# A change to a kernel

A Trainium2 kernel in raw Bass. Each change is traced through the code before it is run; then its result is given, and at the end why.

## The inputs

The reference program's inputs, by name, type and shape:

~~~text
x: float32 [64, 128, 512]
adj: float32 [128, 128]
L0_gnn_bias: float32 [128]
L1_gnn_bias: float32 [512]
L2_gnn_bias: float32 [512]
L3_gnn_W_lang: float32 [512, 512]
L3_gnn_W_grav: float32 [512, 512]
L3_gnn_W_V: float32 [512, 512]
L3_gnn_W_O: float32 [512, 512]
L3_gnn_gate_logit: float32 []
L3_gnn_log_sigma: float32 []
~~~

## The kernel

This version passes the check below. Parts that the changes do not touch are left out, as marked.

~~~python
import concourse.bass as bass
from concourse import mybir
from contextlib import ExitStack
F32 = mybir.dt.float32
F16 = mybir.dt.float16
ALU = mybir.AluOpType
ACT = mybir.ActivationFunctionType
AX = mybir.AxisListType
def gnn_kernel(nc, x, adj, bias0, bias1, bias2, w_lang, w_grav, w_v, w_o, gate_logit, log_sigma, out):
    NB, L, N = x.shape
    P = 128
    assert L == P
    T = N // P
    G = 4
    NG = NB // G
# ... lines 16 to 21 left out
    XN_SCALE = 2.0 ** 8
    ADJ_SCALE = 2.0 ** 10
    W1_SCALE = 2.0 ** 8
    XW_SCALE = 2.0 ** 6
# ... lines 26 to 30 left out
    with ctx:
        ctx.enter_context(nc.allow_non_contiguous_dma(reason="biases of one element per partition"))
        def sb(name, shape, dt):
            return ctx.enter_context(nc.sbuf_tensor(name, shape, dt))
        def sem(name):
            return ctx.enter_context(nc.semaphore(name))
        bank = [ctx.enter_context(nc.psum_tensor(f"bank{i}", [P, N], F32)) for i in range(8)]
        ident = sb("ident", [P, P], F32)
        ones = sb("ones", [P, P], F32)
# ... lines 40 to 42 left out
        adj_off = sb("adj_off", [P, P], F32)
        adj_s = sb("adj_s", [P, P], F32)
        adj_hi = sb("adj_hi", [P, P], F16)
        adj_lo = sb("adj_lo", [P, P], F16)
# ... lines 47 to 63 left out
        x_hi = sb("x_hi", [P, G, N], F16)
        x_lo = sb("x_lo", [P, G, N], F16)
        xw_hi = sb("xw_hi", [P, 2, N], F16)
        xw_lo = sb("xw_lo", [P, 2, N], F16)
        t_sb = sb("t_sb", [P, G, N], F32)
        y_f = sb("y_f", [P, G, N], F32)
        y_hi = sb("y_hi", [P, G, N], F16)
        y_lo = sb("y_lo", [P, G, N], F16)
        h_two = [sb("h_sb0", [P, G, N], F32), sb("h_sb1", [P, G, N], F32)]
# ... lines 73 to 83 left out
        expo = sb("expo", [P, N], F32)
        a_g = sb("a_g", [P, N], F32)
# ... lines 86 to 88 left out
        k_g = sb("k_g", [P, N], F32)
# ... lines 90 to 98 left out
        rstd = sb("rstd", [P, 5, G], F32)
        nmr = sb("nmr", [P, 4, G], F32)
# ... lines 101 to 105 left out
        coef = sb("coef", [P, 2, G], F32)
        xa = [x_in, xb]
        sqr = t_sb
        xn_f = y_f
        xn_hi, xn_lo = y_hi, y_lo
        ss = sb("ss", [P, G * T], F32)
        ssm = sb("ssm", [P, G * T], F32)
        rs = sb("rs", [P, 5, G * T], F32)
        s_sb = h_two[0]
        work = t3
        a_sb = o_sb
        w_stage = [y_f, t_sb, xb, x_in]
        wot = yt_hi[:, :, :, :].rearrange("p a t n -> p (a t n)").bitcast(F32).rearrange(
            "p (t n) -> p t n", t=T)
        prod_f = yt_lo[:, :, :, :].rearrange("p a t n -> p (a t n)").bitcast(F32).rearrange(
            "p (t n) -> p t n", t=T)
# ... lines 122 to 127 stand in the diff
        xa_in = [sem("xa_in0"), sem("xa_in1")]
        squared = sem("squared")
        x_turned = sem("x_turned")
        ss_done = sem("ss_done")
        rs_link = sem("rs_link")
        rs_sqrt = sem("rs_sqrt")
        rb_done = sem("rb_done")
        xn_done = sem("xn_done")
        xnhi_done = sem("xnhi_done")
        xnlo_done = sem("xnlo_done")
        sim_done = sem("sim_done")
        w_in = sem("w_in")
        s_copied = sem("s_copied")
        s_turned = sem("s_turned")
        s_mirrored = sem("s_mirrored")
# ... lines 143 to 165 left out
        xwhi_done = sem("xwhi_done")
        xwlo_done = sem("xwlo_done")
# ... lines 168 to 170 left out
        dve_link = sem("dve_link")
# ... lines 172 to 174 left out
        norm_ready = sem("norm_ready")
        yhi_done = sem("yhi_done")
        yf_done = sem("yf_done")
        ylo_done = sem("ylo_done")
        h_done = sem("h_done")
# ... lines 180 to 186 left out
        gram_done = sem("gram_done")
        sq_ready = sem("sq_ready")
        pe_bc = sem("pe_bc")
        dist_done = sem("dist_done")
        exp_done = sem("exp_done")
        ag_done = sem("ag_done")
        cg_ready = sem("cg_ready")
        cl_ready = sem("cl_ready")
        kg_done = sem("kg_done")
        k_done = sem("k_done")
        t3_done = sem("t3_done")
        st3_done = sem("st3_done")
        o_done = sem("o_done")
        out_sent = sem("out_sent")
        pool_link = sem("pool_link")
        RS_LINKS, DG_LINKS = 6, 9
# ... lines 203 to 209 stand in the diff
        GRAM_BANK = bank[6]
        BC_BANK = bank[7]
        MIX_N, WIDE_N, TR_N = 3 * G, 2 * T + 2 * G, T + 1
        mix_of = lambda layer, g, b: MIX_N * g + G * layer + b
        GRAV, LANG = 0, 1
        yt_of = lambda which, g, j: WIDE_N * g + T * which + j
        u_of = lambda g, b: WIDE_N * g + 2 * T + b
        ku_of = lambda g, b: WIDE_N * g + 2 * T + G + b
        def stages_before(i):
            if isinstance(i, int):
                return min(i, NG), max(i - 1, 0), max(i - 2, 0)
            return i, i - 1, i - 2
        def r_of(i, what):
            order = ["ln0", "ln3", "ln1", "lang", "ln2"]
            if isinstance(i, int):
                fronts, backs, tails = stages_before(i)
                here = {"ln0": i < NG, "ln1": i < NG, "ln2": i < NG, "lang": 1 <= i <= NG, "ln3": i >= 2}
                return 3 * fronts + backs + tails + [w for w in order if here[w]].index(what)
            return 5 * i - 3 + order.index(what)
        LINKS = (3 * 5, 17, 6)
        def links_before(i):
            if isinstance(i, int):
# ... lines 232 to 234 left out
        def bcast_mid(ap, n):
            return ap.rearrange("p (a m) -> p a m", a=1).to_broadcast([P, n, ap.shape[1]])
        def bcast_last(ap, m):
            return ap.rearrange("p (n a) -> p n a", a=1).to_broadcast([P, ap.shape[1], m])
        def tiles(ap):
            return ap.rearrange("p (t m) -> p t m", t=T)
        block = ctx.enter_context(nc.Block())
        @block.sync
        def _(eng):
# ... lines 244 to 254 left out
            with eng.Fori(1, NG // 2) as pair:
                for u in range(2):
                    eng.wait_ge(xn_done, (2 * pair + u - 1) * G)
                    eng.wait_ge(x_turned, (2 * pair + u - 1) * G)
                    load_xa(2 * pair + u, u)
# ... lines 260 to 281 left out
            with eng.Fori(2, NG - 1) as i:
                next_x(i + 1)
                store(i - 2)
            for g in range(NG - 3, NG):
                store(g)
            eng.wait_ge(out_sent, 16 * NG)
        @block.tensor
        def _(eng):
            def product3(dst, a_hi, a_lo, b_hi, b_lo, start, stop):
                eng.matmul(dst, a_hi, b_hi, start=start, stop=False)
                eng.matmul(dst, a_hi, b_lo, start=False, stop=False)
                return eng.matmul(dst, a_lo, b_hi, start=False, stop=stop)
            def turn_x(q, u, b, loads=0, first=False):
# ... lines 295 to 298 left out
                for t in range(T):
                    c = slice(t * P, (t + 1) * P)
                    last = eng.transpose(XT_BANK[b % 2][:, c], xa[u][:, b, c], ident[:, :])
                last.then_inc(x_turned, 1)
            def spread_norms(q, u, b, first=False):
# ... lines 304 to 307 left out
                for t in range(T):
                    c = b * T + t
                    last = eng.transpose(RB_BANK[b % 2][:, t * P:(t + 1) * P],
                                         rs[:, 3 + u, c:c + 1].to_broadcast([P, P]), ident[:, :])
                last.then_inc(rb_done, 1)
            def similarity(q, b, first=False, end=False):
                eng.wait_ge(xnlo_done, q * G + b + 1)
                eng.wait_ge(xnhi_done, q * G + b + 1)
                for t in range(T):
                    c = slice(t * P, (t + 1) * P)
                    r = slice(t * P, N)
                    last = product3(S_BANK[t][:, t * P:N], xn_hi[:, b, c], xn_lo[:, b, c],
                                    xn_hi[:, b, r], xn_lo[:, b, r], start=first, stop=end)
                last.then_inc(sim_done, 1)
# ... lines 322 to 339 left out
            with eng.Fori(0, NG // 2 - 1) as pair:
                sim_group(2 * pair + 1, 1, loads=pair + 2)
                sim_group(2 * pair + 2, 0, loads=pair + 2)
            sim_group(NG - 1, 1, end=True)
            for i in range(1, T):
                for j in range(i):
                    eng.wait_ge(s_copied, j + 1)
                    last = eng.transpose(bank[4 + i][:, j * P:(j + 1) * P], s_sb[:, j, i * P:(i + 1) * P], ident[:, :])
                last.then_inc(s_turned, 1)
            eng.wait_ge(w_in, 64)
            eng.wait_ge(s_copied, T)
            for f in range(T):
                if f >= 2:
                    eng.wait_ge(wot_done, f - 1)
                for e in range(T):
                    last = eng.transpose(bank[f % 2][:, e * P:(e + 1) * P],
                                         w_stage[3][:, f, e * P:(e + 1) * P], ident[:, :])
                last.then_inc(wot_turned, 1)
            eng.wait_ge(wot_done, T)
            k = 0
            for lhs, rhs in ((w_stage[1], w_stage[1]), (w_stage[0], w_stage[0]), (w_stage[2], wot)):
                for d in range(T):
                    if k >= 2:
                        eng.wait_ge(prod_hi, k - 1)
                    for e in range(T):
                        last = eng.matmul(bank[2 + k % 2][:, :], lhs[:, e, d * P:(d + 1) * P], rhs[:, e, :],
                                          start=(e == 0), stop=(e == T - 1))
                    last.then_inc(prod_done, 1)
                    k += 1
            eng.wait_ge(a_done, T)
            for t in range(T):
                for s in range(T):
                    last = eng.matmul(bank[4][:, t:t + 1], a_sb[:, s, t * P:(t + 1) * P], ones[:, 0:1],
                                      start=(s == 0), stop=(s == T - 1))
            last.then_inc(dg_done, 1)
            eng.wait_ge(dg_link, DG_LINKS)
            eng.wait_ge(s_mirrored, T - 1)
            for t in range(T):
                last = eng.transpose(bank[5][:, t * P:(t + 1) * P], dcol[:, 4, t:t + 1].to_broadcast([P, P]), ident[:, :])
            last.then_inc(db_done, 1)
            def xw(g, b, first=False):
# ... lines 381 to 391 stand in the diff
                if not first:
                    eng.wait_ge(mix_used, m - 1)
            def spread(g, b, first=False):
                n = G * g + b
                eng.wait_ge(xwlo_done, n + 1)
                mix_bank(mix_of(0, g, b), first)
                for t in range(T):
                    c = slice(t * P, (t + 1) * P)
                    last = product3(MIX_BANK[b % 2][:, :], xw_hi[:, b % 2, c], xw_lo[:, b % 2, c],
                                    an_hi[:, t, :], an_lo[:, t, :], start=(t == 0), stop=(t == T - 1))
                last.then_inc(pe_mix, 1)
            def mix(layer, g, b):
                eng.wait_ge(yhi_done, 2 * G * g + G * (layer - 1) + b + 1)
                eng.wait_ge(ylo_done, 2 * G * g + G * (layer - 1) + b + 1)
                mix_bank(mix_of(layer, g, b))
                product3(MIX_BANK[b % 2][:, :], w1_hi[:, :], w1_lo[:, :], y_hi[:, b, :], y_lo[:, b, :],
                         start=True, stop=True).then_inc(pe_mix, 1)
            def turn_h(g, par, j, first=False):
                if j == 0:
                    eng.wait_ge(h_done, G * (g + 1))
                if not first:
                    eng.wait_ge(tr_used, TR_N * g + j - (j > 0))
                for b in range(G):
                    last = eng.transpose(TR_BANK[j % 2][:, b * P:(b + 1) * P], h_two[par][:, b, j * P:(j + 1) * P],
                                         ident[:, :])
                last.then_inc(pe_tr, 1)
# ... lines 418 to 420 left out
            def yt(which, g, j, first=False):
# ... lines 422 to 426 left out
                for d in range(T):
                    last = product3(WIDE_BANK[j % 2][:, :], p_hi[:, d, c], p_lo[:, d, c], ht_hi[:, d, :], ht_lo[:, d, :],
                                    start=(d == 0), stop=(d == T - 1))
                last.then_inc(pe_wide, 1)
            def grams(which, g, first=False):
                eng.wait_ge(wide_used, yt_of(which, g, T - 1) + 1)
                if not first:
                    eng.wait_ge(gram_done, 2 * g + which)
                for b in range(G):
                    c = slice(b * P, (b + 1) * P)
                    for j in range(T):
                        last = product3(GRAM_BANK[:, c], yt_hi[:, which, j, c], yt_lo[:, which, j, c],
                                        ht_hi[:, j, c], ht_lo[:, j, c], start=(j == 0), stop=(j == T - 1))
                last.then_inc(pe_gram, 1)
            def u_product(g, b):
                wide_bank(u_of(g, b))
                c = slice(b * P, (b + 1) * P)
                for d in range(T):
                    last = product3(WIDE_BANK[b % 2][:, :], ht_hi[:, d, c], ht_lo[:, d, c], m_hi[:, d, :], m_lo[:, d, :],
                                    start=(d == 0), stop=(d == T - 1))
                last.then_inc(pe_wide, 1)
            def spread_column(which, g):
# ... lines 449 to 451 left out
                else:
                    eng.wait_ge(norm_ready, r_of(g + 1, "lang") + 1)
                    eng.wait_ge(dist_done, g + 1)
                for b in range(G):
                    col = (sq[:, 0, b:b + 1], rstd[:, 4, b:b + 1])[which]
                    last = eng.transpose(BC_BANK[:, b * P:(b + 1) * P], col.to_broadcast([P, P]), ident[:, :])
                last.then_inc(pe_bc, 1)
            def turn_k(g):
                eng.wait_ge(k_done, g + 1)
                for b in range(G):
                    c = slice(b * P, (b + 1) * P)
                    last = eng.transpose(TR_BANK[0][:, c], k_sb[:, c], ident[:, :])
                last.then_inc(pe_tr, 1)
            def ku(g, b):
                eng.wait_ge(tr_used, TR_N * (g + 1))
                wide_bank(ku_of(g, b))
                c = slice(b * P, (b + 1) * P)
                product3(WIDE_BANK[b % 2][:, :], kt_hi[:, c], kt_lo[:, c], u_hi[:, b, :], u_lo[:, b, :],
                         start=True, stop=True).then_inc(pe_wide, 1)
            def iteration(i, par, front=True, back=True, tail=True):
# ... lines 472 to 479 stand in the diff
                    if tail and b == 0:
                        turn_k(c)
                    if tail and b > 0:
                        ku(c, b - 1)
                    if back:
                        for j in TURNS[b]:
                            turn_h(g, 1 - par, j, first=first_back and j < 2)
                    if front and b + 2 < G:
                        xw(i, b + 2)
                if tail:
                    ku(c, G - 1)
                if back:
                    for j in range(T):
                        yt(GRAV, g, j, first=first_back and j < 2)
                if front:
                    mix(1, i, 0)
                    mix(1, i, 1)
                if back:
# ... lines 498 to 501 left out
                if back:
# ... lines 503 to 512 left out
                if back:
# ... lines 514 to 517 left out
                if back:
# ... lines 519 to 524 left out
            iteration(0, 0, back=False, tail=False)
            iteration(1, 1, tail=False)
            with eng.Fori(1, NG // 2) as pair:
                iteration(2 * pair, 0)
                iteration(2 * pair + 1, 1)
            iteration(NG, 0, front=False)
            iteration(NG + 1, 1, front=False, back=False)
        @block.scalar
        def _(eng):
# ... lines 534 to 541 left out
            def split_hi(q, b, first=False):
# ... lines 543 to 545 left out
                eng.activation(xn_hi[:, b, :], xn_f[:, b, :], ACT.Copy).then_inc(xnhi_done, 1)
# ... lines 547 to 559 left out
            with eng.Fori(1, NG - 1) as q:
                norm_group(q)
            norm_group(NG - 1, end=True)
            eng.wait_ge(sim_done, NB)
            for t in range(T):
                eng.activation(s_sb[:, t, t * P:N], S_BANK[t][:, t * P:N], ACT.Copy,
                               scale=1.0 / (XN_SCALE * XN_SCALE * NB)).then_inc(s_copied, 1)
            for i in range(1, T):
                eng.wait_ge(s_turned, i)
                eng.activation(s_sb[:, i, 0:i * P], bank[4 + i][:, 0:i * P], ACT.Copy).then_inc(s_mirrored, 1)
            for f in range(T):
                eng.wait_ge(wot_turned, f + 1)
                eng.activation(wot[:, :, f * P:(f + 1) * P], tiles(bank[f % 2][:, :]), ACT.Copy).then_inc(wot_done, 1)
            k = 0
            for dst, scale in ((pg_hi, P_SCALE), (pl_hi, P_SCALE), (m_hi, M_SCALE)):
                for d in range(T):
# ... lines 576 to 578 left out
                    eng.activation(prod_f[:, k % T, :], bank[2 + k % 2][:, :], ACT.Copy, scale=scale).then_inc(anhi_done, 1)
                    eng.activation(dst[:, d, :], bank[2 + k % 2][:, :], ACT.Copy, scale=scale).then_inc(prod_hi, 1)
                    k += 1
            eng.wait_ge(dg_link, 1)
            eng.activation(dcol[:, 1, :], dcol[:, 0, :], ACT.Sqrt).then_inc(dg_sqrt, 1)
            for t in range(T):
                eng.wait_ge(anf_done, t + 1)
                eng.activation(an_hi[:, t, :], an_f[:, t, :], ACT.Copy).then_inc(anhi_done, 1)
            eng.preload_act_table_set("natural_log_exp_and_others")
            eng.wait_ge(small_in, 96)
            eng.activation(gate[:, 2:3], gate[:, 0:1], ACT.Exp, scale=-1.0).then_inc(gate_exp, 1)
            eng.activation(gate[:, 3:4], gate[:, 1:2], ACT.Exp, scale=-2.0).then_inc(gate_exp, 1)
            def x_split(g, b, first=False):
                if b == 0:
                    eng.wait_ge(x3_in, 16 * (g + 1))
                if not first:
                    eng.wait_ge(pe_xw, G * (g - 1) + b + 1)
                eng.activation(x_hi[:, b, :], x_in[:, b, :], ACT.Copy).then_inc(xhi_done, 1)
            def xw_split(g, b, first=False):
# ... lines 598 to 604 stand in the diff
                eng.wait_ge(var_ready, k + 1)
                src = half_var[:, row, :] if row < 4 else sq_h[:, :]
                eng.activation(ln_v[:, row, :], src, ACT.Ln, scale=-2.0).then_inc(act_link, 1)
                eng.wait_ge(act_link, k + 1)
                eng.activation(r0[:, row, :], ln_v[:, row, :], ACT.Exp, scale=-0.5).then_inc(r0_ready, 1)
            def y_split(layer, i):
                eng.wait_ge(norm_ready, r_of(i, f"ln{layer}") + 1)
                for b in range(G):
                    eng.activation(y_hi[:, b, :], t_sb[:, b, :], ACT.Identity, bias=nmr[:, layer, b:b + 1],
                                   scale=rstd[:, layer, b:b + 1]).then_inc(yhi_done, 1)
            def turned_split(dst, k, j, scale):
                eng.wait_ge(pe_tr, k + 1)
                eng.activation(dst, TR_BANK[j % 2][:, :], ACT.Copy, scale=scale).then_inc(trhi_done, 1)
# ... lines 618 to 624 stand in the diff
                    xw_split(i, 0, first_front)
                    xw_split(i, 1, first_front)
                for b in range(G):
                    if tail and b == 0:
                        turned_split(kt_hi[:, :], TR_N * c + T, 0, K_SCALE)
                    if back:
                        for j in TURNS[b]:
# ... lines 632 to 637 stand in the diff
                    wide_split(yt_hi[:, GRAV, 0, :], yt_of(GRAV, g, 0), 0, 1.0 / P_SCALE)
                if front:
                    y_split(0, i)
                if back:
                    wide_split(yt_hi[:, GRAV, 1, :], yt_of(GRAV, g, 1), 1, 1.0 / P_SCALE)
                if tail:
                    root_of(i, "ln3")
                if back:
                    for j in range(2, T):
                        wide_split(yt_hi[:, GRAV, j, :], yt_of(GRAV, g, j), j, 1.0 / P_SCALE)
                if tail:
                    eng.wait_ge(norm_ready, r_of(i, "ln3") + 1)
                    if not (isinstance(i, int) and i == 2):
                        eng.wait_ge(out_sent, 16 * c)
                    for b in range(G):
                        eng.activation(o_sb[:, b, :], t3[:, b, :], ACT.Identity, bias=nmr[:, 3, b:b + 1],
                                       scale=rstd[:, 3, b:b + 1]).then_inc(o_done, 1)
                if front:
                    root_of(i, "ln1")
                if back:
                    eng.wait_ge(pe_gram, 2 * g + GRAV + 1)
                    eng.activation(gram[:, GRAV, :], GRAM_BANK[:, :], ACT.Copy, scale=-2.0).then_inc(gram_done, 1)
                    wide_split(yt_hi[:, LANG, 0, :], yt_of(LANG, g, 0), 0, 1.0 / P_SCALE)
                if front:
                    y_split(1, i)
                if back:
                    wide_split(yt_hi[:, LANG, 1, :], yt_of(LANG, g, 1), 1, 1.0 / P_SCALE)
                    wide_split(yt_hi[:, LANG, 2, :], yt_of(LANG, g, 2), 2, 1.0 / P_SCALE)
                    eng.wait_ge(dist_done, g + 1)
                    eng.activation(expo[:, :], dist[:, :], ACT.Exp, scale=gate[:, 5:6]).then_inc(exp_done, 1)
                    wide_split(yt_hi[:, LANG, 3, :], yt_of(LANG, g, 3), 3, 1.0 / P_SCALE)
                    wide_split(u_hi[:, 0, :], u_of(g, 0), 0, 1.0 / M_SCALE)
                    eng.wait_ge(pe_gram, 2 * g + LANG + 1)
                    eng.activation(gram[:, LANG, :], GRAM_BANK[:, :], ACT.Copy).then_inc(gram_done, 1)
                    root_of(i, "lang")
# ... lines 673 to 698 stand in the diff
                eng.wait_ge(squared, q * G + b + 1)
                if b == 0 and not (isinstance(q, int) and q == 0):
                    eng.wait_ge(rs_link, q * RS_LINKS)
                eng.tensor_reduce(ss[:, b * T:(b + 1) * T], tiles(sqr[:, b, :]), AX.X, ALU.add).then_inc(ss_done, 1)
            def norms(q, u, meanwhile=None):
                k = [0]
                def link(ins):
                    k[0] += 1
                    ins.then_inc(rs_link, 1)
                    if k[0] < RS_LINKS:
                        eng.wait_ge(rs_link, q * RS_LINKS + k[0])
                eng.wait_ge(ss_done, G * (q + 1))
                link(eng.tensor_scalar(ssm[:, :], ss[:, :], 1e-24, None, ALU.max))
                if meanwhile:
                    meanwhile()
# ... lines 714 to 717 left out
                link(eng.tensor_scalar(rs[:, 2, :], rs[:, 2, :], -0.5 * XN_SCALE, 1.5 * XN_SCALE, ALU.mult, ALU.add))
# ... lines 719 to 740 left out
            with eng.Fori(0, NG // 2 - 1) as pair:
                norm_group(2 * pair + 1, 1)
                norm_group(2 * pair + 2, 0)
            norm_group(NG - 1, 1, end=True)
# ... lines 745 to 758 left out
            with eng.Fori(1, TOP_ROUNDS) as r:
# ... lines 760 to 776 left out
            dg(eng.tensor_scalar(dcol[:, 0, :], bank[4][:, 0:T], 2.0 ** -110, None, ALU.max))
            dg(eng.tensor_scalar(dcol[:, 6, :], bank[4][:, 0:T], 0.0, None, ALU.is_gt))
# ... lines 779 to 782 left out
            dg(eng.tensor_scalar(dcol[:, 3, :], dcol[:, 3, :], -0.5, 1.5, ALU.mult, ALU.add))
# ... lines 784 to 789 left out
            for t in range(T):
                eng.scalar_tensor_tensor(out=an_f[:, t, :], in0=a_sb[:, t, :], scalar=dcol[:, 5, t:t + 1],
                                         in1=bank[5][:, :], op0=ALU.mult, op1=ALU.mult).then_inc(anf_done, 1)
# ... lines 793 to 795 left out
            eng.wait_ge(gate_exp, 2)
            eng.tensor_scalar(gate[:, 4:5], gate[:, 2:3], 1.0, None, ALU.add).then_inc(gate_done, 1)
            eng.tensor_scalar(gate[:, 5:6], gate[:, 3:4], -0.5, None, ALU.mult).then_inc(gate_done, 1)
            eng.wait_ge(gate_done, 2)
            eng.reciprocal(gate[:, 6:7], gate[:, 4:5]).then_inc(gate_done, 1)
            eng.wait_ge(gate_done, 3)
            eng.tensor_scalar(gate[:, 7:8], gate[:, 6:7], -1.0, 1.0, ALU.mult, ALU.add).then_inc(gate_done, 1)
            eng.wait_ge(gate_done, 4)
            def iteration(i, par, front=True, back=True, tail=True):
                g, c = i - 1, i - 2
                base = links_before(i)
                k = [0]
                def link(ins):
                    k[0] += 1
                    ins.then_inc(dve_link, 1)
# ... lines 811 to 826 stand in the diff
                def measure(layer, b):
                    eng.wait_ge(mix_used, mix_of(layer, i, b) + 1)
                    eng.bn_stats(stats[:, layer, b, :], t_sb[:, b, :]).then_inc(stat_done, 1)
                def two_sums(layer, b):
                    add_up(layer, b)
                    add_up(layer, b + 1)
                    measure(layer, b)
                    measure(layer, b + 1)
                def refine(row, what, source):
                    eng.wait_ge(r0_ready, r_of(i, what) + 1)
                    link(eng.tensor_tensor(r_t[:, row, :], r0[:, row, :], r0[:, row, :], ALU.mult))
                    link(eng.tensor_tensor(r_t[:, row, :], r_t[:, row, :], source, ALU.mult))
                    return eng.scalar_tensor_tensor(out=rstd[:, row, :], in0=r_t[:, row, :], scalar=1.5,
                                                    in1=r0[:, row, :], op0=ALU.add, op1=ALU.mult)
                def layer_norm(layer):
                    what = f"ln{layer}"
                    if layer < 3:
                        eng.wait_ge(stat_done, mix_of(layer, i, G - 1) + 1)
                    else:
                        eng.wait_ge(st3_done, G * c + G)
                    eng.memset(held[:, 1:2], 0.0)
                    for b in range(G):
                        ins = eng.bn_aggr(mv[:, layer, b, :], stats[:, layer, b, :])
                    link(ins)
                    eng.tensor_scalar(half_var[:, layer, :], mv[:, layer, :, 1], LN_EPS, -0.5, ALU.add, ALU.mult).then_inc(var_ready, 1)
                    link(refine(layer, what, half_var[:, layer, :]))
# ... lines 853 to 863 stand in the diff
                                             op0=ALU.mult, op1=ALU.subtract).then_inc(tr_used, 1)
                def wide_rest(dst, hi, k, j, scale):
                    eng.wait_ge(widehi_done, (WIDE_N - G) * g + k + 1)
                    eng.scalar_tensor_tensor(out=dst, in0=WIDE_BANK[j % 2][:, :], scalar=scale, in1=hi,
                                             op0=ALU.mult, op1=ALU.subtract).then_inc(wide_used, 1)
                def yt_rest(which, j):
                    wide_rest(yt_lo[:, which, j, :], yt_hi[:, which, j, :], T * which + j, j, 1.0 / P_SCALE)
                def u_rest(b):
                    wide_rest(u_lo[:, b, :], u_hi[:, b, :], 2 * T + b, b, 1.0 / M_SCALE)
                def squares(which):
                    eng.wait_ge(gram_done, 2 * g + which + 1)
                    link(eng.tensor_tensor(tiles(diag[:, :]), tiles(gram[:, which, :]), bcast_mid(ident[:, :], G), ALU.mult))
                    ins = eng.tensor_reduce(sq[:, which, :], tiles(diag[:, :]), AX.X, ALU.add)
                    if which == GRAV:
                        ins.then_inc(sq_ready, 1)
# ... lines 879 to 881 left out
                def last_sum(b):
                    w = ku_of(c, b)
                    eng.wait_ge(pe_wide, w + 1)
                    if not (isinstance(i, int) and i == 2):
                        eng.wait_ge(o_done, G * (c - 1) + b + 1)
                    eng.scalar_tensor_tensor(out=t3[:, b, :], in0=WIDE_BANK[b % 2][:, :], scalar=1.0 / K_SCALE,
                                             in1=h_two[par][:, b, :], op0=ALU.mult, op1=ALU.add).then_inc(wide_used, 1)
# ... lines 889 to 893 left out
                if tail:
                    eng.wait_ge(cl_ready, c + 1)
                    link(eng.tensor_tensor(tiles(k_l[:, :]), tiles(a_l[:, :]), bcast_last(coef[:, 1, :], P), ALU.mult))
                    eng.wait_ge(kg_done, c + 1)
                    eng.tensor_tensor(k_sb[:, :], k_l[:, :], k_g[:, :], ALU.add).then_inc(k_done, 1)
                for b in range(G):
                    if front:
                        add_up(0, b)
                        measure(0, b)
                    if tail and b == 0:
                        turned_rest(kt_lo[:, :], kt_hi[:, :], TR_N * c + T, 0, K_SCALE)
                    if tail and b > 0:
                        last_sum(b - 1)
                    if back:
                        for j in TURNS[b]:
                            turned_rest(ht_lo[:, j, :], ht_hi[:, j, :], TR_N * g + j, j, 1.0)
                    if front and b + 2 < G:
                        xw_rest(b + 2)
                if tail:
                    last_sum(G - 1)
                if front:
# ... lines 915 to 923 stand in the diff
                    layer_norm(3)
                if back:
                    yt_rest(GRAV, 2)
                    yt_rest(GRAV, 3)
                if front:
                    two_sums(1, 0)
                    two_sums(1, 2)
                    layer_norm(1)
# ... lines 932 to 940 stand in the diff
                    link(eng.scalar_tensor_tensor(out=diag[:, :], in0=BC_BANK[:, :], scalar=-0.5, in1=gram[:, GRAV, :],
                                                  op0=ALU.mult, op1=ALU.add))
                    link(eng.scalar_tensor_tensor(out=tiles(dist[:, :]), in0=bcast_last(sq[:, 0, :], P), scalar=-0.5,
                                                  in1=tiles(diag[:, :]), op0=ALU.mult, op1=ALU.add))
                    eng.tensor_scalar(dist[:, :], dist[:, :], 0.0, None, ALU.max).then_inc(dist_done, 1)
                    yt_rest(LANG, 2)
                    yt_rest(LANG, 3)
                    eng.wait_ge(ag_done, g + 1)
                    link(eng.tensor_reduce(deg[:, 0, :], tiles(a_g[:, :]), AX.X, ALU.add))
                    link(eng.tensor_scalar(deg_c[:, 0, :], deg[:, 0, :], NORM_EPS, None, ALU.max))
                    link(eng.reciprocal(inv_deg[:, 0, :], deg_c[:, 0, :]))
                    eng.tensor_scalar(coef[:, 0, :], inv_deg[:, 0, :], gate[:, 7:8], None, ALU.mult).then_inc(cg_ready, 1)
                    u_rest(0)
                    squares(LANG)
                    eng.tensor_scalar(sq_h[:, :], sq[:, 1, :], NORM_EPS * NORM_EPS, -0.5, ALU.max, ALU.mult).then_inc(var_ready, 1)
                    link(eng.scalar_tensor_tensor(out=tiles(a_l[:, :]), in0=tiles(gram[:, LANG, :]), scalar=0.0,
                                                  in1=bcast_mid(adj_off[:, :], G), op0=ALU.max, op1=ALU.mult))
                    link(refine(4, "lang", sq_h[:, :]))
                    eng.tensor_copy(r_t[:, 4, 0:1], rstd[:, 4, 0:1]).then_inc(norm_ready, 1)
                    if front:
                        two_sums(2, 0)
                    u_rest(1)
# ... lines 963 to 971 stand in the diff
                    link(eng.tensor_reduce(deg[:, 1, :], tiles(a_l[:, :]), AX.X, ALU.add))
                    link(eng.tensor_tensor(deg_r[:, :], deg[:, 1, :], rstd[:, 4, :], ALU.mult))
                    link(eng.tensor_scalar(deg_c[:, 1, :], deg_r[:, :], NORM_EPS, None, ALU.max))
                    link(eng.reciprocal(inv_deg[:, 1, :], deg_c[:, 1, :]))
                    eng.scalar_tensor_tensor(out=coef[:, 1, :], in0=inv_deg[:, 1, :], scalar=gate[:, 6:7],
                                             in1=rstd[:, 4, :], op0=ALU.mult, op1=ALU.mult).then_inc(cl_ready, 1)
                    u_rest(3)
                elif front:
# ... lines 980 to 988 stand in the diff
            iteration(1, 1, tail=False)
            iteration(2, 0)
            iteration(3, 1)
            with eng.Fori(2, NG // 2) as pair:
                iteration(2 * pair, 0)
                iteration(2 * pair + 1, 1)
            iteration(NG, 0, front=False)
            iteration(NG + 1, 1, front=False, back=False)
        @block.gpsimd
        def _(eng):
            eng.memset(zeros[:, :], 0.0).then_inc(const_set, 1)
            eng.memset(ones[:, :], 1.0).then_inc(const_set, 1)
            eng.wait_ge(const_set, 2)
            eng.affine_select(out=ident[:, :], in_=zeros[:, :], compare_op=ALU.not_equal, fill=1.0, base=0,
                              pattern=[[-1, P]], channel_multiplier=1).then_inc(const_set, 1)
            eng.affine_select(out=not_eye[:, :], in_=ones[:, :], compare_op=ALU.not_equal, fill=0.0, base=0,
# ... lines 1005 to 1009 left out
            with eng.Fori(0, NG) as q:
# ... lines 1011 to 1029 left out
            made(eng.tensor_tensor(adj_off[:, :], adj_sb[:, :], not_eye[:, :], ALU.mult))
            made(eng.tensor_scalar(adj_s[:, :], adj_sb[:, :], ADJ_SCALE, 0.0, ALU.mult, ALU.add))
            made(eng.tensor_copy(adj_hi[:, :], adj_s[:, :]))
            eng.tensor_tensor(adj_lo[:, :], adj_s[:, :], adj_hi[:, :], ALU.subtract).then_inc(adj_made, 1)
            made(eng.tensor_tensor(w1_f[:, :], adj_sb[:, :], adj_sb[:, :], ALU.mult))
            made(eng.tensor_tensor(w1_f[:, :], w1_f[:, :], ident[:, :], ALU.add))
            made(eng.tensor_scalar(w1_f[:, :], w1_f[:, :], W1_SCALE, 0.0, ALU.mult, ALU.add))
            made(eng.tensor_copy(w1_hi[:, :], w1_f[:, :]))
            eng.tensor_tensor(w1_lo[:, :], w1_f[:, :], w1_hi[:, :], ALU.subtract).then_inc(adj_made, 1)
            k2 = 0
            for hi, lo in ((pg_hi, pg_lo), (pl_hi, pl_lo), (m_hi, m_lo)):
                for d in range(T):
                    eng.wait_ge(prod_hi, k2 + 1)
                    eng.tensor_tensor(lo[:, d, :], prod_f[:, k2 % T, :], hi[:, d, :], ALU.subtract).then_inc(prod_lo, 1)
                    k2 += 1
            def x_rest(g, b, first=False):
                if not first:
                    eng.wait_ge(mix_used, mix_of(0, g - 1, b) + 1)
                eng.wait_ge(xhi_done, G * g + b + 1)
# ... lines 1049 to 1073 stand in the diff
            with eng.Fori(1, NG - 1) as i:
                iteration(i)
            iteration(NG - 1, prep=False)
            iteration(NG, front=False)
_INS = ['x', 'adj', 'L0_gnn_bias', 'L1_gnn_bias', 'L2_gnn_bias', 'L3_gnn_W_lang', 'L3_gnn_W_grav', 'L3_gnn_W_V',
        'L3_gnn_W_O', 'L3_gnn_gate_logit', 'L3_gnn_log_sigma']
_OUT = (64, 128, 512)
def kernel(**inputs):
    import numpy as np
    import concourse.bacc as bacc
    from concourse.bass_utils import run_bass_kernel_spmd as run
    nc = bacc.Bacc("TRN2", target_bir_lowering=False, num_devices=1)
    arrays, args = {}, []
    for name in _INS:
        a = np.asarray(inputs[name])
        if a.ndim == 0:
            a = a.reshape(1, 1)
        a = np.ascontiguousarray(a)
        arrays[f"in_{name}"] = a
        args.append(nc.dram_tensor(f"in_{name}", a.shape, mybir.dt.from_np(a.dtype), kind="ExternalInput").ap())
# ... lines 1094 to 1097 left out
~~~

## The check

Each version is built for the chip and then run in the instruction-level simulator with its race detector on. The run must end, and the outputs must be finite and agree with the reference within bounds. A version can fail by a data race, a semaphore race, a deadlock, NaN or inf, wrong values, a read of memory that it has not written, or a refusal by the build. The simulator fills memory that was never written with NaN and refuses most reads of bytes that still belong to an earlier tile.

## Change 1, to the kernel above

~~~diff
--- before.py
+++ after.py
@@ -122,6 +122,7 @@
         an_f = prod_f
         top8 = sb("top8", [P, T, 8], F32)
         held = sb("held", [P, 2], F32)
+        pool_held = sb("pool_held", [P, 1], F32)
         dcol = sb("dcol", [P, 8, T], F32)
         const_set = sem("const_set")
         small_in = sem("small_in")
@@ -203,7 +204,7 @@
         S_BANK = bank[0:4]
         XT_BANK = [bank[4], bank[7]]
         RB_BANK = [bank[5], bank[6]]
-        XW_BANK = bank[0]
+        XW_BANK = [bank[0], bank[6]]
         MIX_BANK = [bank[1], bank[2]]
         WIDE_BANK = [bank[3], bank[4]]
         TR_BANK = [bank[5], bank[7]]
@@ -381,11 +382,13 @@
                 n = G * g + b
                 eng.wait_ge(xhi_done, n + 1)
                 eng.wait_ge(xlo_done, n + 1)
-                if not first:
-                    eng.wait_ge(xwlo_done, n)
+                if b >= 2:
+                    eng.wait_ge(xwlo_done, n - 1)
+                if b == 1 and not first:
+                    eng.wait_ge(gram_done, 2 * (g - 1))
                 for t in range(T):
                     c = slice(t * P, (t + 1) * P)
-                    last = product3(XW_BANK[:, c], x_hi[:, b, c], x_lo[:, b, c], adj_hi[:, :], adj_lo[:, :],
+                    last = product3(XW_BANK[b % 2][:, c], x_hi[:, b, c], x_lo[:, b, c], adj_hi[:, :], adj_lo[:, :],
                                     start=True, stop=True)
                 last.then_inc(pe_xw, 1)
             def mix_bank(m, first=False):
@@ -472,8 +475,8 @@
                 g, c = i - 1, i - 2
                 first_front, first_back = front and not back and not tail, back and not tail
                 if front:
-                    xw(i, 0, first=first_front)
-                    xw(i, 1)
+                    xw(i, 0)
+                    xw(i, 1, first=not tail)
                 for b in range(G):
                     if front:
                         spread(i, b, first=first_front and b < 2)
@@ -598,7 +601,7 @@
                 eng.wait_ge(pe_xw, G * g + b + 1)
                 if not first:
                     eng.wait_ge(pe_mix, mix_of(0, g, b - 2) + 1 if b >= 2 else mix_of(0, g - 1, b + 2) + 1)
-                eng.activation(xw_hi[:, b % 2, :], XW_BANK[:, :], ACT.Copy, scale=XW_SCALE / ADJ_SCALE).then_inc(xwhi_done, 1)
+                eng.activation(xw_hi[:, b % 2, :], XW_BANK[b % 2][:, :], ACT.Copy, scale=XW_SCALE / ADJ_SCALE).then_inc(xwhi_done, 1)
             def root_of(i, what):
                 row = {"ln0": 0, "ln1": 1, "ln2": 2, "ln3": 3, "lang": 4}[what]
                 k = r_of(i, what)
@@ -618,7 +621,10 @@
             def wide_split(dst, w, j, scale):
                 eng.wait_ge(pe_wide, w + 1)
                 eng.activation(dst, WIDE_BANK[j % 2][:, :], ACT.Copy, scale=scale).then_inc(widehi_done, 1)
-            def iteration(i, front=True, back=True, tail=True, prep=True):
+            def h_row(par, b):
+                eng.activation(h_two[par][:, b, :], t_sb[:, b, :], ACT.Identity, bias=nmr[:, 2, b:b + 1],
+                               scale=rstd[:, 2, b:b + 1]).then_inc(h_done, 1)
+            def iteration(i, par, front=True, back=True, tail=True, prep=True):
                 g, c = i - 1, i - 2
                 first_front = front and not back and not tail
                 if front:
@@ -632,6 +638,9 @@
                             turned_split(ht_hi[:, j, :], TR_N * g + j, j, 1.0)
                     if front and b + 2 < G:
                         xw_split(i, b + 2)
+                if front and prep:
+                    for b in range(G):
+                        x_split(i + 1, b)
                 if front:
                     root_of(i, "ln0")
                 if back:
@@ -673,26 +682,30 @@
                     wide_split(u_hi[:, 1, :], u_of(g, 1), 1, 1.0 / M_SCALE)
                 if front:
                     root_of(i, "ln2")
-                if front and prep:
-                    x_split(i + 1, 0)
-                    x_split(i + 1, 1)
                 if back:
                     wide_split(u_hi[:, 2, :], u_of(g, 2), 2, 1.0 / M_SCALE)
-                if front and prep:
-                    x_split(i + 1, 2)
-                    x_split(i + 1, 3)
+                if front:
+                    eng.wait_ge(norm_ready, r_of(i, "ln2") + 1)
+                    for b in range(2):
+                        h_row(par, b)
                 if back:
                     wide_split(u_hi[:, 3, :], u_of(g, 3), 3, 1.0 / M_SCALE)
+                if front:
+                    for b in range(2, G):
+                        h_row(par, b)
             for b in range(G):
                 x_split(0, b, first=True)
-            iteration(0, back=False, tail=False)
-            iteration(1, tail=False)
-            iteration(2)
-            with eng.Fori(3, NG - 1) as i:
-                iteration(i)
-            iteration(NG - 1, prep=False)
-            iteration(NG, front=False)
-            iteration(NG + 1, front=False, back=False)
+            iteration(0, 0, back=False, tail=False)
+            iteration(1, 1, tail=False)
+            iteration(2, 0)
+            iteration(3, 1)
+            with eng.Fori(2, NG // 2 - 1) as pair:
+                iteration(2 * pair, 0)
+                iteration(2 * pair + 1, 1)
+            iteration(NG - 2, 0)
+            iteration(NG - 1, 1, prep=False)
+            iteration(NG, 0, front=False)
+            iteration(NG + 1, 1, front=False, back=False)
         @block.vector
         def _(eng):
             def sum_squares(q, b):
@@ -811,16 +824,18 @@
                     eng.wait_ge(dve_link, base + k[0])
                 def xw_rest(b):
                     eng.wait_ge(xwhi_done, G * i + b + 1)
-                    eng.scalar_tensor_tensor(out=xw_lo[:, b % 2, :], in0=XW_BANK[:, :], scalar=XW_SCALE / ADJ_SCALE,
+                    eng.scalar_tensor_tensor(out=xw_lo[:, b % 2, :], in0=XW_BANK[b % 2][:, :], scalar=XW_SCALE / ADJ_SCALE,
                                              in1=xw_hi[:, b % 2, :], op0=ALU.mult, op1=ALU.subtract).then_inc(xwlo_done, 1)
                 def add_up(layer, b):
                     m = mix_of(layer, i, b)
                     eng.wait_ge(pe_mix, m + 1)
                     if layer == 0:
                         eng.wait_ge(xb_done, G * i + b + 1)
+                        if not (isinstance(i, int) and i == 0):
+                            eng.wait_ge(h_done, G * (i - 1) + b + 1)
                         scale, other = 1.0 / (XW_SCALE * AN_SCALE), xb[:, b, :]
                     else:
-                        eng.wait_ge(yhi_done, 2 * G * i + G * (layer - 1) + b + 1)
+                        eng.wait_ge(ylo_done, 2 * G * i + G * (layer - 1) + b + 1)
                         scale, other = 1.0 / W1_SCALE, (bias1_row, bias2_row)[layer - 1][:, :]
                     eng.scalar_tensor_tensor(out=t_sb[:, b, :], in0=MIX_BANK[b % 2][:, :], scalar=scale,
                                              in1=other, op0=ALU.mult, op1=ALU.add).then_inc(mix_used, 1)
@@ -853,11 +868,6 @@
                     link(eng.scalar_tensor_tensor(out=nmr[:, layer, :], in0=mv[:, layer, :, 0], scalar=-1.0,
                                                   in1=rstd[:, layer, :], op0=ALU.mult, op1=ALU.mult))
                     eng.tensor_copy(r_t[:, layer, 0:1], rstd[:, layer, 0:1]).then_inc(norm_ready, 1)
-                def y_full(layer, b):
-                    if not (isinstance(i, int) and i == 0 and layer == 0):
-                        eng.wait_ge(ylo_done, 2 * G * i + G * (layer - 1) + b + 1)
-                    eng.tensor_scalar(y_f[:, b, :], t_sb[:, b, :], rstd[:, layer, b:b + 1], nmr[:, layer, b:b + 1],
-                                      ALU.mult, ALU.add).then_inc(yf_done, 1)
                 def turned_rest(dst, hi, n, j, scale):
                     eng.wait_ge(trhi_done, n + 1)
                     eng.scalar_tensor_tensor(out=dst, in0=TR_BANK[j % 2][:, :], scalar=scale, in1=hi,
@@ -915,9 +925,6 @@
                     layer_norm(0)
                 if back:
                     yt_rest(GRAV, 0)
-                if front:
-                    for b in range(G):
-                        y_full(0, b)
                 if back:
                     yt_rest(GRAV, 1)
                 if tail:
@@ -932,9 +939,6 @@
                 if back:
                     squares(GRAV)
                     yt_rest(LANG, 0)
-                if front:
-                    for b in range(G):
-                        y_full(1, b)
                 if back:
                     yt_rest(LANG, 1)
                     eng.wait_ge(pe_bc, 2 * g + 1)
@@ -963,9 +967,6 @@
                     if front:
                         two_sums(2, 2)
                         layer_norm(2)
-                        for b in range(G):
-                            eng.tensor_scalar(h_two[par][:, b, :], t_sb[:, b, :], rstd[:, 2, b:b + 1],
-                                              nmr[:, 2, b:b + 1], ALU.mult, ALU.add).then_inc(h_done, 1)
                     u_rest(2)
                     eng.wait_ge(pe_bc, 2 * g + 2)
                     link(eng.tensor_tensor(a_l[:, :], BC_BANK[:, :], a_l[:, :], ALU.mult))
@@ -980,9 +981,6 @@
                     two_sums(2, 0)
                     two_sums(2, 2)
                     layer_norm(2)
-                    for b in range(G):
-                        eng.tensor_scalar(h_two[par][:, b, :], t_sb[:, b, :], rstd[:, 2, b:b + 1], nmr[:, 2, b:b + 1],
-                                          ALU.mult, ALU.add).then_inc(h_done, 1)
                 want = LINKS[0] * front + LINKS[1] * back + LINKS[2] * tail
                 assert k[0] == want, (k[0], want, front, back)
             iteration(0, 0, back=False, tail=False)
@@ -1049,25 +1047,29 @@
                 eng.tensor_tensor(x_lo[:, b, :], x_in[:, b, :], x_hi[:, b, :], ALU.subtract).then_inc(xlo_done, 1)
                 eng.tensor_scalar(xb[:, b, :], x_in[:, b, :], 1.0, bias0_col[:, :], ALU.mult, ALU.add).then_inc(xb_done, 1)
             def y_rest(layer, i):
+                eng.wait_ge(norm_ready, r_of(i, f"ln{layer}") + 1)
+                eng.tensor_tensor(pool_held[:, :], ones[:, 0:1], ones[:, 0:1], ALU.mult)
                 for b in range(G):
                     n = 2 * G * i + G * layer + b
+                    eng.tensor_scalar(y_f[:, b, :], t_sb[:, b, :], rstd[:, layer, b:b + 1], nmr[:, layer, b:b + 1],
+                                      ALU.mult, ALU.add).then_inc(yf_done, 1)
                     eng.wait_ge(yf_done, n + 1)
                     eng.wait_ge(yhi_done, n + 1)
                     eng.tensor_tensor(y_lo[:, b, :], y_f[:, b, :], y_hi[:, b, :], ALU.subtract).then_inc(ylo_done, 1)
             def iteration(i, front=True, back=True, prep=True):
                 g = i - 1
-                if front:
-                    y_rest(0, i)
-                    y_rest(1, i)
-                if back:
-                    eng.wait_ge(exp_done, g + 1)
-                    eng.tensor_tensor(tiles(a_g[:, :]), tiles(expo[:, :]), bcast_mid(adj_off[:, :], G), ALU.mult).then_inc(ag_done, 1)
-                if back:
-                    eng.wait_ge(cg_ready, g + 1)
-                    eng.tensor_tensor(tiles(k_g[:, :]), tiles(a_g[:, :]), bcast_last(coef[:, 0, :], P), ALU.mult).then_inc(kg_done, 1)
                 if front and prep:
                     for b in range(G):
                         x_rest(i + 1, b)
+                if front:
+                    y_rest(0, i)
+                    y_rest(1, i)
+                if back:
+                    eng.wait_ge(exp_done, g + 1)
+                    eng.tensor_tensor(tiles(a_g[:, :]), tiles(expo[:, :]), bcast_mid(adj_off[:, :], G), ALU.mult).then_inc(ag_done, 1)
+                if back:
+                    eng.wait_ge(cg_ready, g + 1)
+                    eng.tensor_tensor(tiles(k_g[:, :]), tiles(a_g[:, :]), bcast_last(coef[:, 0, :], P), ALU.mult).then_inc(kg_done, 1)
             for b in range(G):
                 x_rest(0, b, first=True)
             iteration(0, back=False)
~~~

### Trace

1. The hunks, in order.
 - `pool_held`, [P,1] F32, is added.
 - `XW_BANK` becomes `[bank[0], bank[6]]`; bank 6 is also `GRAM_BANK`.
 - `xw`: the `xwlo_done` wait becomes n-1 for b>=2, a `gram_done` wait is added for b==1, and the caller passes `first=not tail`.
 - ScalarE: `xw_split` indexes the bank; `h_row` is new; `x_split(i+1)` moves up; `h_row` takes over `h_done`; the loop is paired by parity.
 - VectorE: `xw_rest` indexes the bank; `add_up` gains an `h_done` wait and swaps `yhi_done` for `ylo_done`; `y_full` and the h writes go.
 - GpSimd: `y_rest` computes `y_f`; `x_rest` moves to the front of the iteration.

2. Bank 0 and bank 6 inside one group, i=5, so n=20..23. `xw(5,0)` writes bank 0 without a wait for the bank itself. The last user was `xw(4,2)`, n=18; `spread(4,2)` waited on `xwlo_done` 19 earlier on the same TensorE queue. `xwlo_done` comes from `xw_rest`, which itself waited on `xwhi_done`, so both readers are finished. `xw(5,2)`, n=22, waits on 21, which is the completion of n=20. `xw(5,3)` waits on 22, the completion of n=21. Both counts fit.

3. Does bank 6 collide with the Gram products? `xw(5,1)` waits on `gram_done` 2*(5-1)=8. Groups 0 to 3 give two each, so 8 means the LANG copy of group 3 is done, and group 3 is the back group of iteration 4. In the other direction, `grams(GRAV,4)` in iteration 5 needs `wide_used` of the last `yt`, and the `yt` calls follow the b loop. In that loop `spread(5,3)` waited on `xwlo_done` 24, so ScalarE and VectorE have left bank 6 before grams start. ScalarE's Gram copies are the printed readers of `GRAM_BANK`; `squares` reads `gram` in SBUF. The Trainium skill's PSUM page makes any two-engine overlap in one bank and quadrant an error; here each pair is separated by a semaphore.

4. First and last trips. For i=0 and i=1 `first=not tail` is true and no gram wait is made; at i=1 it would have been 0, and no Gram product has run. In the setup bank 6 held the transpose for row 2, and TensorE waited on `s_mirrored` T-1 before the group loop. Bank 0 held the `wot` transposes, closed by `wot_done` T. For i=2 the wait is 2, group 0's two copies. Iterations NG and NG+1 have no front.

5. Each `product3` of `xw` into a 128-column slice opens with start=True and finishes before the next slice opens. Clearing the bits of the bank therefore spoils no open group, in bank 6 as in bank 0.

6. Can `x_split(i+1)`, now ahead of `root_of(i,"ln0")`, block for ever? It waits on `x3_in` 16*(i+2) and on `pe_xw` 4i+b+1. The latter was already met by `xw_split(i,b)`. On the sync queue `next_x(i+1)` stands behind `store(i-3)`, whose `o_done` belongs to ScalarE iteration i-1. At i=2, `next_x(3)` precedes `store(0)`. The waits in `next_x` are left out; its evident need is that x_in of group i be consumed, and `x_rest(i)` now comes at the front of GpSimd iteration i-1, earlier than before. No printed cycle.

7. `x_rest(i+1)` waits on `mix_used` at `mix_of(0,i,b)+1`, so xb[b] has been consumed by `add_up(0,b)`, and on `xhi_done`. Overwriting x_lo[b] is safe because `x_split` waited on `pe_xw` of `xw(i,b)`. VectorE reaches `add_up(0,3)` without needing GpSimd's later `y_rest(0,i)`; its `kg_done` c+1 comes from GpSimd iteration i-1. This closes.

8. `y_rest` on GpSimd: `norm_ready` at `r_of(i, ...)+1` is raised by a `tensor_copy` issued after the linked rstd and nmr writes completed. t_sb[b] was confirmed by `measure`, which waits on `mix_used`, and `layer_norm` waits on `stat_done`. The `tensor_scalar` has SBUF operands only and two F32 [P,1] pointers, which suits GpSimd. The read of y_f by the subtraction waits on `yf_done` n+1, n = 8i+4*layer+b. GpSimd is now the only incrementer of `yf_done`, so that count is unambiguous.

9. Is y_f[b] overwritten while the earlier subtraction still reads it? The next write of it follows the next layer's `norm_ready`. That requires `mix(layer+1)`, which waited on `ylo_done` for every b. The same chain covers y_lo and y_hi. The dummy product reads `ones`, set by GpSimd under `const_set`, and nothing reads `pool_held`; between its repeated writes GpSimd waits on `yf_done`, raised by the `tensor_scalar` issued after the earlier write.

10. Who still reads t_sb when VectorE overwrites it? `add_up(1,b)` waits on `ylo_done` 8i+b+1: the subtraction followed both `yf_done` and `yhi_done` of that b, so GpSimd's and ScalarE's reads are finished. Layer 2 waits on 8i+4+b+1, equally right. `add_up(0,b)` at i=5 waits on `h_done` 4*4+b+1=17+b, the row of group 4. For i=0 it is skipped, and t_sb's setup readers ended long before. The new waits also protect rstd and nmr rows 0 to 2 before they are rewritten.

11. `h_row` writes `h_two[par]`. The former content, group i-2, was read by `turn_h` in iteration i-1 and by `last_sum` on VectorE early in iteration i; `norm_ready` for ln2 comes after both. In the last iteration no `add_up` runs, so who orders `last_sum` of group NG-1 behind `h_row`? `last_sum` waits on `pe_wide` of `ku`, and TensorE had waited on `h_done` G*NG in `turn_h`. This closes through TensorE.

12. Deadlock around `h_row`: ScalarE issues `root_of(i,"ln2")` before its ln2 wait, so `layer_norm(2)` gets its r0. `wide_split` of u2 needs bank use freed by `u_rest(0)`, and u3 needs `u_rest(1)`; both precede `layer_norm(2)` on VectorE. `h_row` 2 and 3 follow u3, and VectorE needs them no earlier than iteration i+1. Some TensorE lines there are left out, but no printed edge returns.

13. Loop bounds with NB=64, NG=16: ScalarE runs 0 to 3, then pairs 2 to 6 give 4 to 13, then 14, 15, 16, 17. Integer `r_of(14)` starts at 3*14+13+12=67, equal to 5*14-3. VectorE's link counts are untouched, since the removed instructions were not linked. SBUF growth is one tiny tensor.

14. The riskiest access is the sharing of bank 6, closed by `eng.wait_ge(gram_done, 2 * (g - 1))` one way and by `spread`'s `xwlo_done` wait the other. No fault was met; the remaining doubt lies in left-out lines. The forecast is a pass.

Verdict before the run: it passes the check (chance of passing: 86 in 100).

### Result

The version failed with a data race.

~~~text
RaceCondition: Single-core race (core 0)
WRITE(rstd) without proper synchronization with prior op READ(rstd) which is Pool instruction #163, but this WRITE is only synchronized with Pool instructions through #153.
Prior Instruction I-6457 :  PL TensorScalarPtr out=[dt.float32@y_f_set:[[2048, 128], [1, 512]]] in=[dt.float32@t_sb_set:[[2048, 128], [1, 512]], dt.float32@rstd_set:[[20, 128], [1, 1]], dt.float32@nmr_set:[[16, 128], [1, 1]]] op0=AluOpType.mult reverse0=False op1=AluOpType.add reverse1=False apply_transpose=False is_tensor_scalar_addr=False is_scalar_tensor_tensor=False is_tensor_tensor_scan=False negate_second_output=False  update:S[yf_done]++1
Current Instruction I-4514 : DVE TensorScalarPtr wait:S[dve_link]>=18 out=[dt.float32@rstd_set:[[20, 128], [1, 4]]] in=[dt.float32@r_t_set:[[20, 128], [1, 4]], 1.5, dt.float32@r0_set:[[20, 128], [1, 4]]] op0=AluOpType.add reverse0=False op1=AluOpType.mult reverse1=False apply_transpose=False is_tensor_scalar_addr=False is_scalar_tensor_tensor=True is_tensor_tensor_scan=False negate_second_output=False  update:S[dve_link]++1
~~~

## Trying a fix

The DVE write waits for `dve_link` 18. Iteration 0 makes 15 links, so it is `refine` in `layer_norm(0)` of iteration 1, row 0. Pool #163 is the `y_f` product that the change put into `y_rest`; ten instructions after #153 (eight in `x_rest(2)`, the dummy, the product) it is likely row b=0 of `y_rest(0, 1)`. Its new wait uses `r_of(i, "ln0") + 1`, but Pool runs iteration 1 inside `Fori(1, NG - 1)`. The symbolic `5 * i - 3` gives 2 there, the integer branch 3, so the wait is for 3, already met by iteration 0's ln2. The repair must make it 4. The symbolic formula holds from 2 to NG - 1, so peeling iteration 1 leaves `r_of` alone.

~~~diff
--- before.py
+++ after.py
@@ -1074,5 +1074,6 @@
                 x_rest(0, b, first=True)
             iteration(0, back=False)
-            with eng.Fori(1, NG - 1) as i:
+            iteration(1)
+            with eng.Fori(2, NG - 1) as i:
                 iteration(i)
             iteration(NG - 1, prep=False)
~~~

With an integer 1, `y_rest(0, 1)` waits for `norm_ready` 4, which VectorE raises after writing row 0 of `rstd` and `nmr`. Pool still runs 0 to 16 once each, so no increment is lost, and no SBUF is added. From 2 to NG - 1 the two branches of `r_of` agree. The risk is a later fault hidden by this early stop, in the shared bank 6, the moved `x_split` or left-out waits; the printed chains close, so a pass is likely. Chance of passing: 88 in 100.

The patched version passed the check.

The run confirms that peeling iteration 1 on GpSimd removes the reported race and that the check then finds nothing else; the patched version was not run on a chip. The patch cures the fault: `y_rest(0, 1)` now waits for its own group's norm. It gives up only the early start that was the fault, and no part of the change. No other printed place needs mending.

## Why change 1 failed

The deciding rule is in `r_of`: the loop-variable form counts `i - 2` tails before an iteration, -1 at the first GpSimd trip, where the integer form's `max(i - 2, 0)` gives 0.

Before the change `y_full` ran on VectorE, behind the norm in the same queue, so GpSimd needed no such count.

A chip may take group 0's scale and shift into `y_lo` (not run): the engines synchronise only by semaphores, as the Trainium skill says.

The trace in hindsight. Step 8 went wrong. It wrote "`norm_ready` at `r_of(i, ...)+1`" and described the increment, but never put a number on the wait. Step 13 compared the two forms of `r_of` at 14, for ScalarE alone, where both give 67. The place no step visited is GpSimd's own `with eng.Fori(1, NG - 1) as i:`, whose first trip is 1, while ScalarE, VectorE and TensorE run iteration 1 with an integer. Putting 1 and "ln0" into both forms would have shown the mismatch, 2 against 3; for "ln1" both give 4, because the loop-variable form also counts the absent ln3.

One reason given elsewhere fails at the same spot. Step 10 says the new waits protect rstd and nmr before they are rewritten. Those waits cover reads of earlier groups, not this early read of group 1. The bank 6 counts in steps 2 to 4 hold.

To carry over. When a change adds a wait whose count comes from a helper with separate integer and loop-variable forms, evaluate both forms, for each name passed, at the first and the last trip of the loop on the engine that received the wait.
